# A change to a kernel

A Trainium2 kernel in raw Bass. Each change is traced through the code before it is run; then its result is given, and at the end why.

## The inputs

From the reference program:

~~~python
kernel_name = 'mk_cond_resid_d4_seqx_r4_c98ce7'
~~~

The reference program's inputs, by name, type and shape:

~~~text
x: float32 [32, 64, 1024]
itok_B_0_15: int32 [32]
itok_B_0_2: int32 [32]
itok_B_0_7: int32 [32]
L0_cond_weights: float32 [16, 64, 64]
L1_cond_W: float32 [1024, 1024]
L1_cond_lora_A: float32 [16, 1024, 16]
L1_cond_lora_B: float32 [16, 16, 1024]
L2_cond_W: float32 [1024, 1024]
L2_cond_lora_A: float32 [5, 1024, 32]
L2_cond_lora_B_w: float32 [1024, 32]
L3_cond_W: float32 [1024, 1024]
L3_cond_Wr: float32 [8, 1024]
L3_cond_A: float32 [8, 16, 1024]
L3_cond_B: float32 [8, 1024, 16]
~~~

## The kernel

This version passes the check below. Parts that the changes do not touch are left out, as marked.

~~~python
from contextlib import ExitStack
import concourse.bass as bass
from concourse import mybir
F32 = mybir.dt.float32
F32R = mybir.dt.float32r
I32 = mybir.dt.int32
U32 = mybir.dt.uint32
ALU = mybir.AluOpType
ACT = mybir.ActivationFunctionType
P = 128
BANK = 512
LANG_BIAS = 5.0
SCALE2 = 16 / 32
SCALE3 = 32.0 / 16.0
def cond_resid_kernel(nc, x, idx_adapter, idx_labeler, idx_language, w0, w1, a1, w2, a2, b2, w3, b3, out):
    B, T, D = out.shape
    _, NA, _, R1 = a1.shape
    _, NL, _, R2 = a2.shape
    E = w3.shape[2] - D - b3.shape[0]
    R3 = b3.shape[0] // E
    K = D // P
    PER = P // T
    NB = B // PER
    assert PER == 2 and K == 8 and D == 2 * BANK and E * R3 == P and NB % 2 == 0
    ER = E * R3
    C3 = ER + E
    A2C = NL * R2
    EC = C3 + A2C
    XC = D + EC
    SC = C3 + PER * (R2 + R1)
    SEG1 = 3 * R1
    SEG2 = 4 * R2
    LORA = NA * R1 // P
    ROWS = LORA + K
    F3C = 3 * P
    WIDTH_A = [F3C, F3C, D - 2 * F3C + C3]
    LABELERS = [range(3, NL), range(0), range(0, 3)]
    WIDTH = [w + R2 * len(n) for w, n in zip(WIDTH_A, LABELERS)]
    ORDER = [2, 0, 1]
    ACC_A = 3 * (K + 1)
    ACC_B = 3 * ROWS
    def f32(ap):
        return ap.bitcast(F32)
    def above(engine, semaphore, value):
        if not isinstance(value, int) or value > 0:
            engine.wait_ge(semaphore, value)
    def held(engine, value):
        if isinstance(value, int):
            return value
        register = engine.alloc_register()
        engine.reg_mov(register, value)
        return engine.snap(register)
    BASE = 16512
# ... lines 54 to 57 left out
    def at(name, shape, dtype, offset):
        return nc.alloc_sbuf_tensor_at(name, shape, dtype, offset=offset)
    def pair(name, shape, offset):
        size = 4
        for n in shape[1:]:
            size *= n
        return at(name + "_hi", shape, F32R, offset), at(name + "_lo", shape, F32R, offset + size)
    EY = [Y0, Y0 + 8 * K * WIDTH[0], Y0 + 8 * K * (WIDTH[0] + WIDTH[1])]
    W2S = pair("w2s", [P, K, D], X0)
    KH = K // 2
    HALF = 4 * KH * BANK
    MR = [at("mr_left", [P, K, BANK], F32, X0 + 2 * HALF), at("mr_right", [P, K, BANK], F32, X0)]
    TR = [at(f"tr{n + 1}", [P, KH, BANK], F32, X0 + (4 + n) * HALF) for n in range(4)]
    LOW = dict(b11=X0 + 2 * HALF, b21=X0 + 3 * HALF, b22=X0 + HALF, **{f"t{n + 1}": X0 + (4 + n) * HALF for n in range(4)})
    HIGH = dict(b11=EY[2], t1=EY[2] + HALF, t2=EY[0], b21=EY[0] + HALF, t3=EY[0] + 2 * HALF,
                b22=EY[1], t4=EY[1] + HALF)
    MO = {n: (at(f"{n}_hi", [P, KH, BANK], F32R, HIGH[n]), at(f"{n}_lo", [P, KH, BANK], F32R, LOW[n])) for n in HIGH}
    RAWOF = dict(b11=MR[0][:, 0:KH, :], b21=MR[0][:, KH:K, :], b22=MR[1][:, KH:K, :],
                 **{f"t{n + 1}": TR[n][:, :, :] for n in range(4)})
    b1stage = [pair(f"b1stage{n}", [P, BANK], X0 + 5 * HALF + 4096 * n) for n in range(3 * LORA)]
    EX = [pair(f"e{c}", [P, K, WIDTH[c]], EY[c]) for c in range(3)]
    G = [pair(f"g{c}", [P, K, WIDTH_A[c]], at_) for c, at_ in enumerate((EY[1], Z0, EY[0]))]
# ... lines 80 to 83 left out
    TBA = at("tba", [P, K, A2C], F32, Z0)
    TBC = at("tbc", [P, K, C3], F32, Z0 + 4 * K * A2C)
    W1T = [pair("w1t0", [P, K, P], Z0 + 27136), pair("w1t1", [P, K, P], Z0 + 18944)]
    raw = [at(f"raw{n}", [P, K, P], F32, R0 + 4096 * n) for n in range(2)]
    bdraw = [at(f"bdraw{s}", [P, P], F32, R0 + 8192 + 512 * s) for s in range(2)]
    BD = [pair(f"bd{s}", [P, P], R0 + 9216 + 1024 * s) for s in range(2)]
# ... lines 90 to 92 left out
    def small(name, shape, dtype=F32):
        size = 4
        for n in shape[1:]:
            size *= n
        t = at(name, shape, dtype, q[0])
        q[0] += -(-size // 32) * 32
        return t
# ... lines 100 to 119 left out
    XN = (small("xn_hi", [P, SC], F32R), small("xn_lo", [P, SC], F32R))
    GHT = [(small(f"ght{s}_hi", [P, P], F32R), small(f"ght{s}_lo", [P, P], F32R)) for s in range(2)]
# ... lines 122 to 125 left out
    S = pair("s", [P, K, SC], EY[2] + 2 * HALF)
    CS = pair("cs", [P, KH, P], EY[0] + 3 * HALF)
# ... lines 128 to 132 left out
    DS = pair("ds", [P, KH, P], after_a2 + 4 * B1C)
# ... lines 134 to 141 left out
    XA = W1T[0]
    XB = pair("xb", [P, K, P], X0)
    ost = [at(f"ost{n}", [P, BANK], F32, a) for n, a in enumerate((after_a2 + 4 * B1C, after_a2 + 4 * B1C + 2048,
                                                                 X0 + 2048, X0 + 6144))]
    def wide(t):
        return t.rearrange("p k n -> p (k n)")
    sum0 = at("sum0", [P, KH, P], F32, after_a2 + 4 * B1C + 2048)
    held_p1 = at("held_p1", [P, BANK], F32, Z0 + 27136)
    held_p5 = at("held_p5", [P, BANK], F32, Z0 + 27136 + 4096)
    XM = [[wide(CS[z][:, :, :]) for z in range(2)], [wide(XB[z][:, 0:KH, :]) for z in range(2)]]
    with ExitStack() as ctx:
        bank = [ctx.enter_context(nc.psum_tensor(f"bank{n}", [P, BANK], F32)) for n in range(8)]
        def sem(name):
            return ctx.enter_context(nc.semaphore(name))
        b1scr = nc.dram_tensor("b1scr", (NA, 3, R1, XC), F32).ap()
        b2scr = nc.dram_tensor("b2scr", (SEG2, D + C3), F32).ap()
        s_idx = sem("s_idx")
# ... lines 159 to 163 left out
        s_a1 = sem("s_a1")
        s_raw = [sem(f"s_raw{n}") for n in range(2)]
# ... lines 166 to 185 left out
        s_bdz = sem("s_bdz")
# ... lines 187 to 203 left out
        s_sum = sem("s_sum")
        s_oph = sem("s_oph")
        s_opl = sem("s_opl")
# ... lines 207 to 221 left out
        s_tg = sem("s_tg")
# ... lines 223 to 225 left out
        s_dc = sem("s_dc")
        s_top = sem("s_top")
        s_ex = sem("s_ex")
        s_gh = sem("s_gh")
        s_mix = sem("s_mix")
        s_y = sem("s_y")
# ... lines 232 to 234 left out
        NP = NB // 2
        LAST = ROWS - 1 - LORA
        OPS = 6
        PRODUCTS = 7
        PRODUCT = {n: i + 1 for i, n in enumerate(("p1", "p5", "p6", "p2", "p7", "p3", "p4"))}
        SPLIT_HI = {n: i + 1 for i, n in enumerate(("b11", "t1", "t2a", "b21a", "t2b", "b21b", "t3a", "t3b", "b22", "t4"))}
        SPLIT_LO = {n: i + 1 for i, n in enumerate(("b11", "t1a", "t2a", "t1b", "t2b", "b21a", "b21b", "t3a", "t3b", "b22", "t4"))}
        BACK_SUM = {n: i + 1 for i, n in enumerate(("t2", "t4", "t3"))}
        FRONT, BACK, WHOLE = slice(0, KH - 1), slice(KH - 1, KH), slice(0, KH)
        def formed(combination, k):
            if combination == 1:
                return k + 1
            return KH + 3 * k + dict(t3=1, t2=2, t4=3)[f"t{combination}"]
        def in_place(b1scr_rows, c):
            runs = [(0, WIDTH[2])] if c == 2 else [(0, F3C)]
            places = [(lo, hi, b1scr_rows[:, :, :, COLUMN[c] + lo:COLUMN[c] + hi]) for lo, hi in runs]
            if c == 0:
                places.append((F3C, WIDTH[0], b1scr_rows[:, :, :, D + A2COL[0]:XC]))
            return places
        TILES = ((0, 0), (0, 1), (1, 1), (1, 0))
        BA, BB, BC, BD_, YB, RT = 0, 1, 2, 3, 4, 6
        Z1, Z2 = slice(SC, SC + P), slice(SC + P, SC + 2 * P)
        BETWEEN = {(0, 6): (8, 9, 10, 11), (0, 7): (12, 13, 14, 15), (1, 4): (16, 17, 18, 19), (1, 5): (20, 21, 22, 23)}
        WARM = 18
        OUTER = 6
        COLUMN = [0, F3C, 2 * F3C]
# ... lines 261 to 263 left out
        def g_block(n):
            return ORDER[n // K], n % K
        IDENTITIES = [("g", n) if kind else ("w", n) for n in range(K) for kind in ((0, 1) if n >= 2 * F3C // P else (0,))] \
            + [("g", K + k) for k in range(3)] + [("g", 2 * K + 3 + k) for k in range(3)]
        DIAG = {it: n + 1 for n, it in enumerate(IDENTITIES)}
        def stage_bank(r, j):
            return bank[3 * (r % 2) + j]
# ... lines 271 to 273 left out
        def _(sp):
# ... lines 275 to 279 left out
            def load_chunk(m):
                c = ORDER[m]
                for h in range(2):
                    if m == 2 and h == 0:
                        sp.wait_ge(s_g3l, 2 * K)
                    ks = slice(4 * h, 4 * h + 4)
                    sp.dma_start(graw[c][:, ks, :], w3[ks, :, COLUMN[c]:COLUMN[c] + F3C].rearrange("k p n -> p k n")
                                 ).then_inc(s_g3[2 * m - 2 + h], 16)
# ... lines 288 to 294 left out
            def load_rows(r, u, src):
                if isinstance(r, int) and r < 2:
                    sp.wait_ge(s_g3l, 3 * K)
                else:
                    sp.wait_ge(s_w1l, r - 1)
                sp.dma_start(raw[u][:, :, :], src).then_inc(s_raw[u], 16)
            def w1_of(r):
                return w1[r] if isinstance(r, int) else w1[bass.ds(r, 1)].rearrange("a p k n -> p (a k) n")
            def store_lora(r):
                dst = b1scr[r * P // R1:(r + 1) * P // R1]
                for j, c in enumerate(ORDER):
                    sp.wait_ge(s_accl, ACC_A + 3 * r + j + 1)
                    for lo_, hi_, scr in in_place(dst, c):
                        for third, half in enumerate((0, 1, 0)):
                            sp.dma_start(scr[:, third], f32(b1stage[3 * r + j][half][:, lo_:hi_])).then_inc(s_b1st, 16)
# ... lines 310 to 312 left out
            sp.wait_ge(s_acc, ACC_A)
            sp.dma_start(a1raw[:, :, :, :], a1).then_inc(s_a1, 16)
            load_rows(3, 1, w1_of(3))
            store_lora(0)
# ... lines 317 to 319 left out
            with sp.Fori(3, ROWS // 2) as i:
                for u in range(2):
                    load_rows(2 * i + u, u, w1_of(2 * i + u))
            sp.wait_ge(s_idx, 48)
            def index(tile, n, count):
                return sp.value_load(tile[0:1, bass.ds(n, 1)], min_val=0, max_val=count - 1)
            def load_w0(b, s):
                for h in range(PER):
                    a = index(idx_a, PER * b + h, NA)
                    sp.dma_start(bdraw[s][h * T:(h + 1) * T, h * T:(h + 1) * T],
                                 w0[bass.ds(a, 1)].rearrange("a c d -> (a c) d")).then_inc(s_w0[s], 16)
            def load_b1s(b, s):
                for h in range(PER):
                    a = index(idx_a, PER * b + h, NA)
                    lab = index(idx_l, PER * b + h, NL)
                    rows = slice(h * SEG1, (h + 1) * SEG1)
                    for cols, scr_cols in ((slice(0, D + C3), slice(0, D + C3)),
                                           (slice(D + C3 + h * R2, D + C3 + (h + 1) * R2), bass.ds(lab * R2 + (D + C3), R2))):
                        sp.dma_start(f32(b1s[s][rows, cols]),
                                     b1scr[bass.ds(a, 1), :, :, scr_cols].rearrange("a s r c -> (a s r) c")
                                     ).then_inc(s_b1s[s], 16)
            sp.wait_ge(s_bdz, 2)
            load_w0(0, 0)
            load_w0(1, 1)
# ... lines 344 to 354 left out
            def pair_io(p, last):
                if not last:
                    for s in range(2):
                        sp.wait_ge(s_idx, 48)
                        sp.wait_ge(s_bd, 2 * p + s + 1)
                        load_w0(2 * p + 2 + s, s)
                    sp.wait_ge(s_sum, 4 * p + 4)
                    sp.wait_ge(s_opl, OPS * p + 5)
                    for s in range(2):
                        sp.dma_start(raw[s][:, :, :], x[bass.ds(2 * p + 2 + s, 1)].rearrange("a p k t -> p (a k) t")).then_inc(s_raw[s], 16)
                for n, (s, c) in enumerate(TILES):
                    sp.wait_ge(s_idx, 48)
                    if n % 2 == 0:
                        sp.wait_ge(s_ya, 2 * p + n // 2 + 1)
                    else:
                        sp.wait_ge(s_yd, 2 * p + n // 2 + 1)
                    sp.dma_start(orows[bass.ds(2 * p + s, 1)].rearrange("a t d -> (a t) d")[:, c * BANK:(c + 1) * BANK], ost[n][:, :]
                                 ).then_inc(s_st[n], 16)
                    if n % 2 and not last:
                        done = held(sp, 4 * p + n + 1)
                        sp.wait_ge(s_idx, 48)
                        sp.wait_ge(s_y, done)
                        load_b1s(2 * p + 2 + s, s)
            pair_io(0, False)
            with sp.Fori(1, NP - 1) as p:
                pair_io(p, False)
            pair_io(NP - 1, True)
            for n in range(4):
                sp.wait_ge(s_st[n], 16 * NP)
        @block.gpsimd
        def _(pool):
            nc.gpsimd.memset(ident[:, :], 0.0).then_inc(s_id, 1)
            pool.wait_ge(s_id, 1)
            nc.gpsimd.affine_select(out=ident[:, :], in_=ident[:, :], compare_op=ALU.not_equal, fill=1.0,
                                    base=0, pattern=[[-1, P]], channel_multiplier=1).then_inc(s_id, 1)
            pool.wait_ge(s_id, 2)
            def add_identities(items):
                for kind, n in items:
# ... lines 393 to 395 left out
                    else:
# ... lines 397 to 401 left out
                        blk = graw[c][:, k, (k % 3) * P:(k % 3 + 1) * P]
                    nc.gpsimd.tensor_tensor(blk, blk, ident[:, :], ALU.add).then_inc(s_diag, 1)
            def store_b2(m):
                c = ORDER[m]
                pool.wait_ge(s_accl, (K + 1) * (m + 1))
                pool.dma_start(b2scr[:, COLUMN[c]:COLUMN[c] + WIDTH_A[c]], f32(b2stage[:, 0:WIDTH_A[c]])).then_inc(s_b2st, 16)
# ... lines 408 to 412 left out
            for s in range(2):
                nc.gpsimd.memset(bdraw[s][:, :], 0.0).then_inc(s_bdz, 1)
            store_b2(2)
            def diagonal(b, s, free):
                pool.wait_ge(s_w0[s], 16 * b + 32 - 16 * s)
                nc.gpsimd.tensor_tensor(bdraw[s][:, :], bdraw[s][:, :], ident[:, :], ALU.add).then_inc(s_bdc, 1)
                there, spare = held(pool, 2 * b + 1), held(pool, free)
                pool.wait_ge(s_id, 2)
                above(pool, s_mix, spare)
                pool.wait_ge(s_bdc, there)
                nc.gpsimd.tensor_copy(BD[s][0][:, :], bdraw[s][:, :]).then_inc(s_bdc, 1)
                pool.wait_ge(s_bdc, 2 * b + 2)
                nc.gpsimd.tensor_tensor(BD[s][1][:, :], bdraw[s][:, :], f32(BD[s][0][:, :]), ALU.subtract).then_inc(s_bd, 1)
            def choose(b):
                a = [pool.value_load(idx_a[0:1, bass.ds(PER * b + h, 1)], min_val=0, max_val=NA - 1) for h in range(PER)]
                l = [pool.value_load(idx_l[0:1, bass.ds(PER * b + h, 1)], min_val=0, max_val=NL - 1) for h in range(PER)]
                return [(C3 + h * R2, R2, TBA[:, :, bass.ds(l[h] * R2, R2)]) for h in range(PER)] \
                    + [(C3 + PER * R2 + h * R1, R1, a1raw[:, bass.ds(a[h], 1), :, :].rearrange("p a k r -> p (a k) r")) for h in range(PER)]
            def take(b, chosen):
                free, there = held(pool, b), held(pool, 4 * b + 4)
                pool.wait_ge(s_id, 2)
                above(pool, s_nar, free)
                for at_, n, src in chosen:
                    nc.gpsimd.tensor_copy(S[0][:, :, at_:at_ + n], src).then_inc(s_a1c, 1)
                pool.wait_ge(s_id, 2)
                pool.wait_ge(s_a1c, there)
                for at_, n, src in chosen:
                    nc.gpsimd.tensor_tensor(S[1][:, :, at_:at_ + n], src, f32(S[0][:, :, at_:at_ + n]), ALU.subtract).then_inc(s_sel, 1)
            def combine(out_, a, b, op):
                return nc.gpsimd.tensor_tensor(out_, a, b, op).then_inc(s_tr, 1)
            def right_of(n, k):
                b12, b21, b22 = MR[1][:, k, :], MR[0][:, KH + k, :], MR[1][:, KH + k, :]
                if n == 2:
                    pool.wait_ge(s_tr, formed(1, k))
                    combine(TR[1][:, k, :], b22, TR[0][:, k, :], ALU.subtract)
                elif n == 3:
                    combine(TR[2][:, k, :], b22, b12, ALU.subtract)
                else:
                    pool.wait_ge(s_tr, formed(2, k))
                    combine(TR[3][:, k, :], b21, TR[1][:, k, :], ALU.subtract)
            def row_there(k):
                pool.wait_ge(s_ra, 4 * k + 4)
                pool.wait_ge(s_rd, 3 * k + 3)
            def first_sum(p):
                pool.wait_ge(s_raw[1], 16 * p + 16 * (ROWS // 2 + 1))
                pool.wait_ge(s_opl, OPS * p)
                nc.gpsimd.tensor_tensor(tmp[:, :, :], raw[1][:, 0:KH, :], raw[1][:, KH:K, :], ALU.add).then_inc(s_sum, 1)
            pool.wait_ge(s_b1st, 16 * 12 * LORA)
            for k in range(K - 1):
                row_there(k)
                if k < KH:
                    combine(TR[0][:, k, :], MR[1][:, k, :], MR[0][:, k, :], ALU.subtract)
                else:
                    for n in (3, 2, 4):
                        right_of(n, k - KH)
            pool.wait_ge(s_idx, 48)
            pool.wait_ge(s_bdz, 2)
            pool.wait_ge(s_a1, 16)
            r11, r12, r21, r22 = [raw[n // 2][:, n % 2 * KH:(n % 2 + 1) * KH, :] for n in range(4)]
            pool.wait_ge(s_raw[1], 16 * (ROWS // 2 + 1))
            nc.gpsimd.tensor_tensor(sum0[:, :, :], r21, r22, ALU.add).then_inc(s_sum, 1)
            diagonal(0, 0, 0)
            diagonal(1, 1, 0)
            chosen = choose(0)
            pool.wait_ge(s_acc, ACC_A + ACC_B - 2)
            pool.wait_ge(s_rd, 3 * LAST + 2)
            pool.wait_ge(s_ra, 4 * LAST + 2)
            take(0, chosen)
            pool.wait_ge(s_raw[0], 16 * (ROWS // 2 + 1))
            pool.wait_ge(s_opl, 2)
            nc.gpsimd.tensor_tensor(sum0[:, :, :], sum0[:, :, :], r11, ALU.subtract).then_inc(s_sum, 1)
            pool.wait_ge(s_acc, ACC_A + ACC_B)
            pool.wait_ge(s_sum, 2)
            nc.gpsimd.tensor_tensor(tmp[:, :, :], r12, sum0[:, :, :], ALU.subtract).then_inc(s_sum, 1)
            nc.gpsimd.memset(f32(b1s[0][:, D + C3:]), 0.0).then_inc(s_b1z, 1)
            pool.wait_ge(s_s0l, 1)
            nc.gpsimd.memset(f32(b1s[1][:, D + C3:]), 0.0).then_inc(s_b1z, 1)
            take(1, choose(1))
            pool.wait_ge(s_opl, 4)
            nc.gpsimd.tensor_tensor(r21, r11, r21, ALU.subtract).then_inc(s_sum, 1)
            def next_blocks(p):
                take(2 * p + 2, choose(2 * p + 2))
                first_sum(p + 1)
                take(2 * p + 3, choose(2 * p + 3))
                diagonal(2 * p + 2, 0, 4 * p + 2)
                diagonal(2 * p + 3, 1, 4 * p + 4)
            next_blocks(0)
            def pair_sums(p, last):
                pool.wait_ge(s_raw[0], 16 * p + 16 * (ROWS // 2 + 1))
                pool.wait_ge(s_opl, OPS * p + 2)
                nc.gpsimd.tensor_tensor(tmp[:, :, :], tmp[:, :, :], r11, ALU.subtract).then_inc(s_sum, 1)
                pool.wait_ge(s_opl, OPS * p + 3)
                nc.gpsimd.tensor_tensor(tmp[:, :, :], r12, tmp[:, :, :], ALU.subtract).then_inc(s_sum, 1)
                pool.wait_ge(s_opl, OPS * p + 4)
                nc.gpsimd.tensor_tensor(r21, r11, r21, ALU.subtract).then_inc(s_sum, 1)
                if not last:
                    next_blocks(p)
# ... lines 510 to 513 left out
        def _(act):
            def g_hi(n):
                c, k = g_block(n)
                if n < K:
                    act.wait_ge(s_gin[k], 16)
                else:
                    act.wait_ge(s_g3[2 * (n // K) - 2 + k // 4], 16)
                if ("g", n) in DIAG:
                    act.wait_ge(s_diag, DIAG["g", n])
                nc.scalar.activation(G[c][0][:, k, :], graw[c][:, k, :], ACT.Copy).then_inc(s_g3h, 1)
            def w1_hi(r, u):
                if not (isinstance(r, int) and r == 0):
                    act.wait_ge(s_acc, ACC_A + 3 * (r - 1))
                if isinstance(r, int) and r < LORA:
                    act.wait_ge(s_raw[u], 16)
                else:
                    act.wait_ge(s_diag1, r - LORA + 1)
                nc.scalar.activation(W1T[u][0][:, :, :], raw[u][:, :, :], ACT.Copy).then_inc(s_w1h, 1)
# ... lines 532 to 567 left out
            def rows_hi(r, u):
                for j in range(3):
                    act.wait_ge(s_acc, 3 * r + (ACC_A + j + 1))
                    w = WIDTH[ORDER[j]]
                    nc.scalar.activation(b1stage[3 * r + j][0][:, 0:w], stage_bank(u, j)[:, 0:w], ACT.Copy).then_inc(s_acch, 1)
            def rows_raw(r, u, chunks=(1, 2)):
                row = bass.ds(r - LORA, 1)
                for j in chunks:
                    parts = {0: ((MR[0][:, row, 0:F3C], 0, F3C), (TBA[:, row, 3 * R2:A2C], F3C, A2C - 3 * R2)),
                             1: ((MR[0][:, row, F3C:BANK], 0, BANK - F3C), (MR[1][:, row, 0:2 * F3C - BANK], BANK - F3C, 2 * F3C - BANK))}[ORDER[j]]
                    act.wait_ge(s_id, 2)
                    act.wait_ge(s_acc, 3 * r + (ACC_A + j + 1))
                    for dst, lo_, n in parts:
                        nc.scalar.activation(dst.rearrange("p a n -> p (a n)"), stage_bank(u, j)[:, lo_:lo_ + n], ACT.Copy).then_inc(s_ra, 1)
# ... lines 582 to 592 left out
            def split_hi(name, ks):
                nc.scalar.activation(MO[name][0][:, ks, :], RAWOF[name][:, ks, :], ACT.Copy).then_inc(s_mh, 1)
            def operand_hi(dst, src):
                nc.scalar.activation(dst, src, ACT.Copy).then_inc(s_oph, 1)
            def left_hi(p):
                act.wait_ge(s_raw[0], 16 * p + 16 * (ROWS // 2 + 1))
                above(act, s_add, 3 * p)
                operand_hi(XA[0][:, :, :], raw[0][:, :, :])
            def xn_hi(b, to):
                act.wait_ge(s_nar, b + 1)
                above(act, s_small, 3 * b - 2)
                nc.scalar.activation(XN[0][:, :], bank[to][:, 0:SC], ACT.Copy).then_inc(s_xnh, 1)
            def h1_t(b, s):
                act.wait_ge(s_th, 2 * b + 1)
                nc.scalar.activation(h1T[s][:, :], bank[RT + s][0:2 * SEG1, Z1], ACT.Copy).then_inc(s_hts, 1)
            def h2_t(b, s):
                act.wait_ge(s_th, 2 * b + 2)
                nc.scalar.activation(h2T[s][:, :], bank[RT + s][0:SEG2, Z2], ACT.Copy).then_inc(s_hts, 1)
            def ght_hi(b, s):
                act.wait_ge(s_tg, b + 1)
                nc.scalar.activation(GHT[s][0][:, :], bank[RT + s][:, Z1], ACT.Copy).then_inc(s_ghh, 1)
            def exp_of(b):
                act.wait_ge(s_top, b + 1)
                nc.scalar.activation(ex[:, :], top[:, 0:1], ACT.Exp, bias=top[:, 1:2], scale=-1.0).then_inc(s_ex, 1)
            def xm_hi(slot, src):
                nc.scalar.activation(XM[slot][0], src[:, :], ACT.Copy).then_inc(s_xmh, 1)
            def held_back(p, name, dst, src):
                act.wait_ge(s_wide, PRODUCTS * p + PRODUCT[name])
                nc.scalar.activation(dst[:, :], src[:, :], ACT.Copy).then_inc(s_cp, 1)
            def last_tiles_hi(p):
                act.wait_ge(s_add, 3 * p + 3)
                act.wait_ge(s_mix, 4 * p + 1)
                xm_hi(0, bank[BC])
                act.wait_ge(s_y, 4 * p + 1)
                nc.scalar.activation(ost[0][:, :], bank[YB][:, :], ACT.Copy).then_inc(s_ya, 1)
                act.wait_ge(s_wide, PRODUCTS * p + PRODUCT["p4"])
                act.wait_ge(s_mix, 4 * p + 2)
                xm_hi(1, bank[BB])
                act.wait_ge(s_y, 4 * p + 3)
                nc.scalar.activation(ost[2][:, :], bank[YB][:, :], ACT.Copy).then_inc(s_ya, 1)
            def first_pair_hi():
                act.wait_ge(s_acc, ACC_A + ACC_B - 2)
# ... lines 635 to 639 left out
                rows_raw(ROWS - 1, 1, [1])
                act.wait_ge(s_sum, 1)
                operand_hi(CS[0][:, :, :], sum0[:, :, :])
                act.wait_ge(s_rd, 3 * LAST + 1)
# ... lines 644 to 655 left out
                split_hi("t3", BACK)
                act.wait_ge(s_sum, 2)
                operand_hi(DS[0][:, :, :], sum0[:, :, :])
                act.wait_ge(s_raw[1], 16 * (ROWS // 2 + 1))
                operand_hi(XB[0][:, :, :], raw[1][:, :, :])
                act.wait_ge(s_b2st, 16 * 3)
# ... lines 662 to 666 left out
                split_hi("b22", WHOLE)
                h2_t(0, 0)
                act.wait_ge(s_sum, 4)
                operand_hi(CS[0][:, :, :], r21)
                xn_hi(1, YB)
                operand_hi(XB[0][:, 0:KH, :], tmp[:, :, :])
                act.wait_ge(s_trd, BACK_SUM["t4"])
                split_hi("t4", WHOLE)
                h1_t(1, 1)
                exp_of(0)
                act.wait_ge(s_wide, PRODUCT["p7"])
                xm_hi(0, bank[BA])
                act.wait_ge(s_b3, 16)
                nc.scalar.activation(B3[0][:, :], b3raw[:, :], ACT.Copy).then_inc(s_b3h, 1)
                h2_t(1, 1)
                left_hi(1)
                act.wait_ge(s_wide, PRODUCT["p3"])
                xm_hi(1, bank[BD_])
                ght_hi(0, 0)
                exp_of(1)
                xn_hi(2, YB + 1)
                ght_hi(1, 1)
                last_tiles_hi(0)
            def pair_hi(p, last):
                b0, b1 = 2 * p, 2 * p + 1
                made = PRODUCTS * p
                act.wait_ge(s_sum, 4 * p + 1)
                act.wait_ge(s_mix, 4 * p - 1)
                operand_hi(CS[0][:, :, :], tmp[:, :, :])
                h1_t(b0, 0)
                act.wait_ge(s_sum, 4 * p + 2)
                act.wait_ge(s_st[0], 16 * p)
                act.wait_ge(s_st[1], 16 * p)
                operand_hi(DS[0][:, :, :], tmp[:, :, :])
                held_back(p, "p1", held_p1, bank[BA])
                act.wait_ge(s_raw[1], 16 * p + 16 * (ROWS // 2 + 1))
                act.wait_ge(s_mix, 4 * p)
                act.wait_ge(s_st[2], 16 * p)
# ... lines 705 to 707 left out
                held_back(p, "p5", held_p5, bank[BC])
                act.wait_ge(s_sum, 4 * p + 4)
                operand_hi(CS[0][:, :, :], r21)
                exp_of(b0)
                xn_hi(b1, YB)
                act.wait_ge(s_sum, 4 * p + 3)
                operand_hi(XB[0][:, 0:KH, :], tmp[:, :, :])
                ght_hi(b0, 0)
                h1_t(b1, 1)
                act.wait_ge(s_wide, made + PRODUCT["p7"])
                xm_hi(0, bank[BA])
                h2_t(b1, 1)
                if not last:
                    left_hi(p + 1)
                act.wait_ge(s_wide, made + PRODUCT["p3"])
                xm_hi(1, bank[BD_])
                exp_of(b1)
# ... lines 725 to 736 left out
        def _(dve):
            V = nc.vector
            def lo(dst, src, hi, signal):
                V.tensor_tensor(dst, src, f32(hi), ALU.subtract).then_inc(signal, 1)
            def g_lo(n):
                c, k = g_block(n)
                dve.wait_ge(s_g3h, n + 1)
                lo(G[c][1][:, k, :], graw[c][:, k, :], G[c][0][:, k, :], s_g3l)
            def w1_lo(r, u):
                dve.wait_ge(s_w1h, r + 1)
                lo(W1T[u][1][:, :, :], raw[u][:, :, :], W1T[u][0][:, :, :], s_w1l)
# ... lines 748 to 777 left out
            def identity_rows(r, u):
                dve.wait_ge(s_raw[u], 8 * r + (16 - 8 * u))
                blk = raw[u][:, bass.ds(r - LORA, 1), :].rearrange("p a n -> p (a n)")
                V.tensor_tensor(blk, blk, ident[:, :], ALU.add).then_inc(s_diag1, 1)
            def rows_lo(r, u):
                for j in range(3):
                    w = WIDTH[ORDER[j]]
                    dve.wait_ge(s_acch, ACC_A + 3 * r + j + 1)
                    hi, out_ = [b1stage[3 * r + j][z][:, 0:w] for z in range(2)]
                    lo(out_, stage_bank(u, j)[:, 0:w], hi, s_accl)
            def rows_raw(r, u):
                row = bass.ds(r - LORA, 1)
                w = D - 2 * F3C
                dve.wait_ge(s_id, 2)
                dve.wait_ge(s_acc, 3 * r + (ACC_A + 1))
                for dst, lo_, n in ((TBC[:, row, :], w, C3), (TBA[:, row, 0:3 * R2], w + C3, 3 * R2), (MR[1][:, row, 2 * F3C - BANK:BANK], 0, w)):
                    V.tensor_copy(dst.rearrange("p a n -> p (a n)"), stage_bank(u, 0)[:, lo_:lo_ + n]).then_inc(s_rd, 1)
# ... lines 795 to 821 left out
            def split_lo(name, ks, hi_count):
                dve.wait_ge(s_mh, hi_count)
                lo(MO[name][1][:, ks, :], RAWOF[name][:, ks, :], MO[name][0][:, ks, :], s_ml)
            def operand_lo(dst, src, hi, count):
                dve.wait_ge(s_oph, count)
                lo(dst, src, hi, s_opl)
            def left_lo(p):
                operand_lo(XA[1][:, :, :], raw[0][:, :, :], XA[0][:, :, :], OPS * p + 1)
            def xn_lo(b, to):
                dve.wait_ge(s_xnh, b + 1)
                lo(XN[1][:, :], bank[to][:, 0:SC], XN[0][:, :], s_xnl)
            def xm_lo(slot, src, count):
                dve.wait_ge(s_xmh, count)
                lo(XM[slot][1], src[:, :], XM[slot][0], s_xml)
            def ght_lo(b, s):
                dve.wait_ge(s_ghh, b + 1)
                lo(GHT[s][1][:, :], bank[RT + s][:, Z1], GHT[s][0][:, :], s_ghl)
            STEPS = 13
            NARROW_STEPS = 2
            class Steps:
                def __init__(self, b, at_):
                    self.b, self.n = b, at_
                def then(self, ins):
                    ins.then_inc(s_dc, 1)
                    self.n += 1
                def hold(self):
                    dve.wait_ge(s_dc, self.n)
            def first_low_rank(b, s, steps):
                nar = bank[RT + s]
                dve.wait_ge(s_small, 3 * b + 1)
                for h in range(PER):
                    ts, at_ = slice(h * T, (h + 1) * T), C3 + PER * R2 + h * R1
                    steps.then(V.tensor_copy(h1c[ts, h * SEG1:h * SEG1 + 2 * R1].rearrange("p (m r) -> p m r", m=2),
                                             nar[ts, at_:at_ + R1].unsqueeze(1).to_broadcast([T, 2, R1])))
                steps.hold()
                for h in range(PER):
                    ts, at_ = slice(h * T, (h + 1) * T), C3 + PER * R2 + h * R1
                    lo(h1c[ts, h * SEG1 + 2 * R1:(h + 1) * SEG1], nar[ts, at_:at_ + R1], h1c[ts, h * SEG1:h * SEG1 + R1], s_h1c)
            def second_low_rank(b, s, steps):
                nar = bank[RT + s]
                dve.wait_ge(s_small, 3 * b + 2)
                for h in range(PER):
                    ts, at_ = slice(h * T, (h + 1) * T), C3 + h * R2
                    steps.then(V.tensor_scalar(h2c[ts, 0:3, :], nar[ts, at_:at_ + R2].unsqueeze(1).to_broadcast([T, 3, R2]),
                                               SCALE2, None, ALU.mult))
                steps.hold()
                for h in range(PER):
                    ts, at_ = slice(h * T, (h + 1) * T), C3 + h * R2
                    V.scalar_tensor_tensor(h2c[ts, 3, :], nar[ts, at_:at_ + R2], SCALE2, f32(h2c[ts, 0, :]),
                                           ALU.mult, ALU.subtract).then_inc(s_h2c, 1)
            def route(b, s, steps):
                nar = bank[RT + s]
                dve.wait_ge(s_small, 3 * b + 3)
                steps.then(V.tensor_tensor(lg[:, :], nar[:, ER:C3], bias[:, bass.ds(b, 1), :].rearrange("p a e -> p (a e)"), ALU.add))
                logits_there, top_there = held(dve, steps.n), held(dve, b + 1)
                dve.wait_ge(s_id, 2)
                dve.wait_ge(s_dc, logits_there)
                V.max(top[:, :], lg[:, :]).then_inc(s_top, 1)
                dve.wait_ge(s_id, 2)
                dve.wait_ge(s_top, top_there)
                steps.then(V.max_index(topi[:, :], top[:, :], lg[:, :]))
                steps.hold()
                steps.then(V.tensor_copy(topf[:, :], topi[:, 0:2]))
            def gates(b, s, steps):
                nar = bank[RT + s]
                dve.wait_ge(s_ex, b + 1)
                steps.then(V.tensor_scalar(den[:, :], ex[:, :], 1.0, 1.0 / SCALE3, ALU.add, ALU.mult))
                steps.hold()
                steps.then(V.reciprocal(gw[:, 0:1], den[:, :]))
                steps.hold()
                steps.then(V.tensor_tensor(gw[:, 1:2], gw[:, 0:1], ex[:, :], ALU.mult))
                steps.hold()
                for m in range(2):
                    steps.then(V.tensor_scalar(gm[:, m, :], iota[:, :], topf[:, m:m + 1], gw[:, m:m + 1], ALU.is_equal, ALU.mult))
                steps.hold()
                steps.then(V.tensor_tensor(gate[:, :], gm[:, 0, :], gm[:, 1, :], ALU.add))
                steps.hold()
                V.tensor_tensor(gh[:, :, :], nar[:, 0:ER].rearrange("p (e r) -> p e r", e=E),
                                gate[:, :].unsqueeze(2).to_broadcast([P, E, R3]), ALU.mult).then_inc(s_gh, 1)
            def sum_p1(p):
                dve.wait_ge(s_wide, PRODUCTS * p + PRODUCT["p6"])
                dve.wait_ge(s_cp, 2 * p + 1)
                V.tensor_tensor(bank[BB][:, :], bank[BB][:, :], held_p1[:, :], ALU.add).then_inc(s_add, 1)
            def sum_p5(p):
                dve.wait_ge(s_add, 3 * p + 1)
                dve.wait_ge(s_cp, 2 * p + 2)
                V.tensor_tensor(bank[BD_][:, :], bank[BB][:, :], held_p5[:, :], ALU.add).then_inc(s_add, 1)
            def sum_p7(p):
                dve.wait_ge(s_wide, PRODUCTS * p + PRODUCT["p7"])
                V.tensor_tensor(bank[BC][:, :], bank[BB][:, :], held_p5[:, :], ALU.add).then_inc(s_add, 1)
            def last_tiles_lo(p):
                xm_lo(0, bank[BC], 4 * p + 3)
                xm_lo(1, bank[BB], 4 * p + 4)
                for n in (1, 3):
                    dve.wait_ge(s_y, 4 * p + n + 1)
                    V.tensor_copy(ost[n][:, :], bank[YB + 1][:, :]).then_inc(s_yd, 1)
            def back_sum(n, a, b):
                row = slice(KH - 1, KH)
                V.tensor_tensor(TR[n - 1][:, row, :], a, b, ALU.subtract).then_inc(s_trd, 1)
            def first_pair_lo(steps):
# ... lines 922 to 942 left out
                split_lo("b21", FRONT, SPLIT_HI["b21a"])
                dve.wait_ge(s_sum, 3)
                operand_lo(DS[1][:, :, :], sum0[:, :, :], DS[0][:, :, :], 3)
                split_lo("b21", BACK, SPLIT_HI["b21b"])
# ... lines 947 to 953 left out
                split_lo("t3", FRONT, SPLIT_HI["t3a"])
                second_low_rank(0, 0, steps)
                sum_p1(0)
                split_lo("t3", BACK, SPLIT_HI["t3b"])
                sum_p5(0)
                operand_lo(CS[1][:, :, :], r21, CS[0][:, :, :], 5)
                split_lo("b22", WHOLE, SPLIT_HI["b22"])
                xn_lo(1, YB)
                operand_lo(XB[1][:, 0:KH, :], tmp[:, :, :], XB[0][:, 0:KH, :], 6)
                first_low_rank(1, 1, steps)
                split_lo("t4", WHOLE, SPLIT_HI["t4"])
                route(0, 0, steps)
                sum_p7(0)
                gates(0, 0, steps)
                second_low_rank(1, 1, steps)
                xm_lo(0, bank[BA], 1)
                dve.wait_ge(s_b3h, 1)
                lo(B3[1][:, :], b3raw[:, :], B3[0][:, :], s_b3l)
                left_lo(1)
                xm_lo(1, bank[BD_], 2)
                ght_lo(0, 0)
                route(1, 1, steps)
                gates(1, 1, steps)
                xn_lo(2, YB + 1)
                ght_lo(1, 1)
                last_tiles_lo(0)
            def pair_lo(p, last, steps):
                b0, b1 = 2 * p, 2 * p + 1
                ops = OPS * p
                operand_lo(CS[1][:, :, :], tmp[:, :, :], CS[0][:, :, :], ops + 2)
                first_low_rank(b0, 0, steps)
                operand_lo(DS[1][:, :, :], tmp[:, :, :], DS[0][:, :, :], ops + 3)
# ... lines 986 to 1014 left out
        def _(pe):
            TERMS = ((0, 0), (0, 1), (1, 0))
            def product(to, ob, c, ks):
                w = WIDTH_A[c]
                for k in ks:
                    if ob < K:
                        terms = [(W2S[a][:, k, ob * P:(ob + 1) * P], z) for a, z in TERMS]
                    else:
                        terms = [(B2X[z][:, k, :], z) for z in range(2)]
                    for n, (lhs, z) in enumerate(terms):
                        ins = nc.tensor.matmul(to[:, 0:w], lhs, G[c][z][:, k, 0:w], start=(k == 0 and n == 0),
                                               stop=(k == K - 1 and n == len(terms) - 1), skip_group_check=True)
                return ins
# ... lines 1028 to 1073 left out
            def narrow(b, left, to):
                pe.wait_ge(s_sel, 4 * b + 4)
                if isinstance(b, int) and b == 0:
                    pe.wait_ge(s_s0l, 1)
                above(pe, s_xnl, b)
                for k in range(K):
                    for a, z in TERMS:
                        ins = nc.tensor.matmul(bank[to][:, 0:SC], left[a][:, k, :], S[z][:, k, :], start=(k == 0 and (a, z) == TERMS[0]),
                                               stop=(k == K - 1 and (a, z) == TERMS[-1]), skip_group_check=True)
                ins.then_inc(s_nar, 1)
            LEFT = dict(p1=(XA, 0), p5=(CS, 0), p6=(DS, 0), p2=(XA, KH), p7=(CS, 0), p3=(XB, 0), p4=(XB, KH))
            RIGHT = dict(p1="b11", p5="t1", p6="t2", p2="b21", p7="t3", p3="b22", p4="t4")
            TO = dict(p1=BA, p5=BC, p6=BB, p2=BA, p7=BB, p3=BD_, p4=BB)
            OPENS = ("p1", "p5", "p6")
            def part(name, lo_, hi_):
                (left, k0), right, to = LEFT[name], MO[RIGHT[name]], bank[TO[name]]
                for n in range(lo_, hi_):
                    k, (a, z) = n // 3, TERMS[n % 3]
                    ins = nc.tensor.matmul(to[:, :], left[a][:, k0 + k, :], right[z][:, k, :], start=(name in OPENS and n == 0),
                                           stop=(n == 3 * KH - 1), skip_group_check=True)
                if hi_ == 3 * KH:
                    ins.then_inc(s_wide, 1)
            def mixed(b, s):
                pe.wait_ge(s_bd, b + 1)
                pe.wait_ge(s_xnl, b + 1)
                for a, z in TERMS:
                    ins = nc.tensor.matmul(bank[RT + s][:, 0:SC], BD[s][a][:, :], XN[z][:, :], start=(a, z) == TERMS[0],
                                           stop=(a, z) == TERMS[-1], skip_group_check=True)
                ins.then_inc(s_small, 1)
            def h1_across(b, s):
                pe.wait_ge(s_h1c, 2 * b + 2)
                nc.tensor.matmul(bank[RT + s][0:2 * SEG1, Z1], f32(h1c[:, :]), ident[:, :], is_transpose=True, start=False, stop=True,
                                 skip_group_check=True).then_inc(s_th, 1)
            def h1_into(b, s, p):
                pe.wait_ge(s_hts, 2 * b + 1)
                pe.wait_ge(s_b1s[s], 64 * p + 64)
                nc.tensor.matmul(bank[RT + s][:, 0:C3 + PER * R2], h1T[s][:, :], b1s[s][:, D:], start=False, stop=True,
                                 skip_group_check=True).then_inc(s_small, 1)
            def h2_across(b, s):
                pe.wait_ge(s_h2c, 2 * b + 2)
                nc.tensor.matmul(bank[RT + s][0:SEG2, Z2], f32(h2c[:, :, :]).rearrange("p m r -> p (m r)"), ident[:, :], is_transpose=True,
                                 start=False, stop=True, skip_group_check=True).then_inc(s_th, 1)
            def h2_into(b, s):
                pe.wait_ge(s_hts, 2 * b + 2)
                nc.tensor.matmul(bank[RT + s][:, 0:C3], h2T[s][:, :], b2s[:, D:D + C3], start=False, stop=True,
                                 skip_group_check=True).then_inc(s_small, 1)
            def gated_across(b, s):
                pe.wait_ge(s_gh, b + 1)
                nc.tensor.transpose(bank[RT + s][:, Z1], gh[:, :, :].rearrange("p e r -> p (e r)"), ident[:, :]).then_inc(s_tg, 1)
            def tile(p, n, first, last):
                s, c = TILES[n]
                to, cols = bank[YB + n % 2], slice(c * BANK, (c + 1) * BANK)
                above(pe, s_yd if n % 2 else s_ya, 2 * p + n // 2)
                if n == 1 and not last:
                    pe.wait_ge(s_xnl, 2 * p + 3)
                pe.wait_ge(s_xml, 4 * p + n + 1)
                for a, z in TERMS:
                    ins = nc.tensor.matmul(to[:, :], BD[s][a][:, :], XM[n % 2][z], start=(a, z) == TERMS[0], stop=False, skip_group_check=True)
                ins.then_inc(s_mix, 1)
                nc.tensor.matmul(to[:, :], h1T[s][:, :], b1s[s][:, cols], start=False, stop=False, skip_group_check=True)
                nc.tensor.matmul(to[:, :], h2T[s][:, :], b2s[:, cols], start=False, stop=False, skip_group_check=True)
                pe.wait_ge(s_ghl, 2 * p + s + 1)
                if first and n == 0:
                    pe.wait_ge(s_b3l, 1)
                for a, z in TERMS:
                    ins = nc.tensor.matmul(to[:, :], GHT[s][a][:, :], B3[z][:, cols], start=False, stop=(a, z) == TERMS[-1], skip_group_check=True)
                ins.then_inc(s_y, 1)
            def first_pair_products():
                def there(split):
                    pe.wait_ge(s_ml, SPLIT_LO[split])
                part("p1", 0, 12)
                pe.wait_ge(s_opl, 2)
                there("t1a")
                part("p5", 0, 9)
                there("t1b")
                part("p5", 9, 12)
                narrow(0, XA, YB)
                pe.wait_ge(s_opl, 3)
                there("t2b")
                part("p6", 0, 5)
# ... lines 1154 to 1161 left out
                part("p2", 5, 12)
                pe.wait_ge(s_opl, 4)
                h2_across(0, 0)
                narrow(1, XB, YB)
                pe.wait_ge(s_b2s, 16)
                h2_into(0, 0)
                pe.wait_ge(s_add, 2)
                pe.wait_ge(s_opl, 5)
                there("t3b")
                part("p7", 0, 6)
                mixed(1, 1)
                part("p7", 6, 12)
                pe.wait_ge(s_opl, 6)
                there("b22")
                h1_across(1, 1)
                part("p3", 0, 6)
                h1_into(1, 1, 0)
                part("p3", 6, 12)
                pe.wait_ge(s_add, 3)
                there("t4")
                h2_across(1, 1)
                part("p4", 0, 8)
                gated_across(0, 0)
                h2_into(1, 1)
                part("p4", 8, 12)
                pe.wait_ge(s_opl, 7)
                narrow(2, XA, YB + 1)
                tile(0, 0, True, False)
                gated_across(1, 1)
                for n in range(1, 4):
                    tile(0, n, True, False)
            def pair_products(p, last):
                b0, b1 = 2 * p, 2 * p + 1
                part("p1", 0, 5)
                mixed(b0, 0)
                part("p1", 5, 11)
                h1_across(b0, 0)
                part("p1", 11, 12)
                pe.wait_ge(s_opl, OPS * p + 2)
                part("p5", 0, 4)
                h1_into(b0, 0, p)
                part("p5", 4, 11)
                h2_across(b0, 0)
                part("p5", 11, 12)
                pe.wait_ge(s_opl, OPS * p + 3)
                part("p6", 0, 4)
                h2_into(b0, 0)
                part("p6", 4, 12)
                pe.wait_ge(s_opl, OPS * p + 4)
                narrow(b1, XB, YB)
                pe.wait_ge(s_cp, 2 * p + 1)
# ... lines 1213 to 1216 left out
                pe.wait_ge(s_add, 3 * p + 2)
                pe.wait_ge(s_opl, OPS * p + 5)
                part("p7", 0, 3)
                h1_across(b1, 1)
                part("p7", 3, 8)
                h1_into(b1, 1, p)
                part("p7", 8, 12)
                pe.wait_ge(s_opl, OPS * p + 6)
                part("p3", 0, 3)
                h2_across(b1, 1)
# ... lines 1227 to 1231 left out
                if not last:
                    pe.wait_ge(s_opl, OPS * p + 7)
                    narrow(b0 + 2, XA, YB + 1)
                gated_across(b1, 1)
# ... lines 1236 to 1239 left out
            pe.wait_ge(s_ml, SPLIT_LO["b11"])
            pe.wait_ge(s_opl, 1)
            nc.tensor.matmul(bank[BD_][:, :], XA[0][:, 0, :], MO["b11"][0][:, 0, :], start=True, stop=True, skip_group_check=True)
            first_pair_products()
# ... lines 1244 to 1246 left out
_OUTS = [((32, 64, 1024), "float32")]
def lay_out(x, itok_B_0_15, itok_B_0_2, itok_B_0_7, L0_cond_weights, L1_cond_W, L1_cond_lora_A, L1_cond_lora_B,
            L2_cond_W, L2_cond_lora_A, L2_cond_lora_B_w, L3_cond_W, L3_cond_Wr, L3_cond_A, L3_cond_B):
    import numpy as _np
    def blocks(a):
        return a.reshape(-1, P, a.shape[1] // P, P).transpose(0, 3, 2, 1)
    def front(a):
        return a.reshape(a.shape[0], -1, P, a.shape[2]).transpose(2, 0, 1, 3)
    D = x.shape[2]
# ... lines 1256 to 1268 left out
def kernel(**inputs):
# ... lines 1270 to 1275 left out
    for name, a in lay_out(**{n: _np.asarray(v) for n, v in inputs.items()}):
        a = _np.ascontiguousarray(a)
        arrays[f"in_{name}_dram"] = a
        args.append(nc.dram_tensor(f"in_{name}_dram", a.shape, _mybir.dt.from_np(a.dtype), kind="ExternalInput").ap())
    for i, (shape, dtype) in enumerate(_OUTS):
        dt = _mybir.dt.from_np(_np.dtype(dtype))
        args.append(nc.dram_tensor(f"out_{i}_dram", shape, dt, kind="ExternalOutput").ap())
# ... lines 1283 to 1286 left out
~~~

## The check

Each version is built for the chip and then run in the instruction-level simulator with its race detector on. The run must end, and the outputs must be finite and agree with the reference within bounds. A version can fail by a data race, a semaphore race, a deadlock, NaN or inf, wrong values, a read of memory that it has not written, or a refusal by the build. The simulator fills memory that was never written with NaN and refuses most reads of bytes that still belong to an earlier tile. The race detector takes semaphore waits and drains, with what follows from them, as order. Queue order serves between TensorE's matmuls and transposes, except in the row-tile case below; on another engine it does not order a compute instruction's write after an earlier compute instruction's read, whatever the distance. It also counts as data races, when nothing orders them, two engines on one PSUM bank and 32-partition quadrant, reads included; two matmuls from different row tiles of one tiling mode into one bank and quadrant; and two Pool instructions in which different Q7 cores both read or both write the same 16 partitions, the cores being counted from each operand's start partition. A wait on an engine's compute instruction covers its earlier compute instructions. Most reads of SBUF or PSUM bytes last written under another tensor's name are refused, padding included.

## Change 1, to the kernel above

~~~diff
--- before.py
+++ after.py
@@ -363,6 +363,11 @@
                     for s in range(2):
                         sp.dma_start(raw[s][:, :, :], x[bass.ds(2 * p + 2 + s, 1)].rearrange("a p k t -> p (a k) t")).then_inc(s_raw[s], 16)
                 for n, (s, c) in enumerate(TILES):
+                    if n % 2 and not last:
+                        done = held(sp, 4 * p + n + 1)
+                        sp.wait_ge(s_idx, 48)
+                        sp.wait_ge(s_y, done)
+                        load_b1s(2 * p + 2 + s, s)
                     sp.wait_ge(s_idx, 48)
                     if n % 2 == 0:
                         sp.wait_ge(s_ya, 2 * p + n // 2 + 1)
@@ -370,11 +375,6 @@
                         sp.wait_ge(s_yd, 2 * p + n // 2 + 1)
                     sp.dma_start(orows[bass.ds(2 * p + s, 1)].rearrange("a t d -> (a t) d")[:, c * BANK:(c + 1) * BANK], ost[n][:, :]
                                  ).then_inc(s_st[n], 16)
-                    if n % 2 and not last:
-                        done = held(sp, 4 * p + n + 1)
-                        sp.wait_ge(s_idx, 48)
-                        sp.wait_ge(s_y, done)
-                        load_b1s(2 * p + 2 + s, s)
             pair_io(0, False)
             with sp.Fori(1, NP - 1) as p:
                 pair_io(p, False)
@@ -458,21 +458,22 @@
                 pool.wait_ge(s_opl, OPS * p)
                 nc.gpsimd.tensor_tensor(tmp[:, :, :], raw[1][:, 0:KH, :], raw[1][:, KH:K, :], ALU.add).then_inc(s_sum, 1)
             pool.wait_ge(s_b1st, 16 * 12 * LORA)
+            pool.wait_ge(s_idx, 48)
+            pool.wait_ge(s_bdz, 2)
+            pool.wait_ge(s_a1, 16)
+            r11, r12, r21, r22 = [raw[n // 2][:, n % 2 * KH:(n % 2 + 1) * KH, :] for n in range(4)]
             for k in range(K - 1):
+                if k == K - 2:
+                    diagonal(0, 0, 0)
+                    diagonal(1, 1, 0)
+                    pool.wait_ge(s_raw[1], 16 * (ROWS // 2 + 1))
+                    nc.gpsimd.tensor_tensor(sum0[:, :, :], r21, r22, ALU.add).then_inc(s_sum, 1)
                 row_there(k)
                 if k < KH:
                     combine(TR[0][:, k, :], MR[1][:, k, :], MR[0][:, k, :], ALU.subtract)
                 else:
                     for n in (3, 2, 4):
                         right_of(n, k - KH)
-            pool.wait_ge(s_idx, 48)
-            pool.wait_ge(s_bdz, 2)
-            pool.wait_ge(s_a1, 16)
-            r11, r12, r21, r22 = [raw[n // 2][:, n % 2 * KH:(n % 2 + 1) * KH, :] for n in range(4)]
-            pool.wait_ge(s_raw[1], 16 * (ROWS // 2 + 1))
-            nc.gpsimd.tensor_tensor(sum0[:, :, :], r21, r22, ALU.add).then_inc(s_sum, 1)
-            diagonal(0, 0, 0)
-            diagonal(1, 1, 0)
             chosen = choose(0)
             pool.wait_ge(s_acc, ACC_A + ACC_B - 2)
             pool.wait_ge(s_rd, 3 * LAST + 2)
@@ -673,17 +674,17 @@
                 act.wait_ge(s_trd, BACK_SUM["t4"])
                 split_hi("t4", WHOLE)
                 h1_t(1, 1)
+                h2_t(1, 1)
+                left_hi(1)
                 exp_of(0)
                 act.wait_ge(s_wide, PRODUCT["p7"])
                 xm_hi(0, bank[BA])
                 act.wait_ge(s_b3, 16)
                 nc.scalar.activation(B3[0][:, :], b3raw[:, :], ACT.Copy).then_inc(s_b3h, 1)
-                h2_t(1, 1)
-                left_hi(1)
                 act.wait_ge(s_wide, PRODUCT["p3"])
                 xm_hi(1, bank[BD_])
+                exp_of(1)
                 ght_hi(0, 0)
-                exp_of(1)
                 xn_hi(2, YB + 1)
                 ght_hi(1, 1)
                 last_tiles_hi(0)
@@ -960,20 +961,20 @@
                 split_lo("b22", WHOLE, SPLIT_HI["b22"])
                 xn_lo(1, YB)
                 operand_lo(XB[1][:, 0:KH, :], tmp[:, :, :], XB[0][:, 0:KH, :], 6)
+                sum_p7(0)
                 first_low_rank(1, 1, steps)
                 split_lo("t4", WHOLE, SPLIT_HI["t4"])
+                second_low_rank(1, 1, steps)
                 route(0, 0, steps)
-                sum_p7(0)
                 gates(0, 0, steps)
-                second_low_rank(1, 1, steps)
+                left_lo(1)
                 xm_lo(0, bank[BA], 1)
                 dve.wait_ge(s_b3h, 1)
                 lo(B3[1][:, :], b3raw[:, :], B3[0][:, :], s_b3l)
-                left_lo(1)
+                route(1, 1, steps)
                 xm_lo(1, bank[BD_], 2)
+                gates(1, 1, steps)
                 ght_lo(0, 0)
-                route(1, 1, steps)
-                gates(1, 1, steps)
                 xn_lo(2, YB + 1)
                 ght_lo(1, 1)
                 last_tiles_lo(0)
@@ -1168,24 +1169,25 @@
                 pe.wait_ge(s_add, 2)
                 pe.wait_ge(s_opl, 5)
                 there("t3b")
-                part("p7", 0, 6)
+                part("p7", 0, 9)
                 mixed(1, 1)
-                part("p7", 6, 12)
+                part("p7", 9, 12)
                 pe.wait_ge(s_opl, 6)
                 there("b22")
+                part("p3", 0, 4)
                 h1_across(1, 1)
-                part("p3", 0, 6)
+                part("p3", 4, 10)
                 h1_into(1, 1, 0)
-                part("p3", 6, 12)
+                part("p3", 10, 12)
                 pe.wait_ge(s_add, 3)
                 there("t4")
+                part("p4", 0, 6)
                 h2_across(1, 1)
-                part("p4", 0, 8)
+                part("p4", 6, 12)
+                pe.wait_ge(s_opl, 7)
+                h2_into(1, 1)
+                narrow(2, XA, YB + 1)
                 gated_across(0, 0)
-                h2_into(1, 1)
-                part("p4", 8, 12)
-                pe.wait_ge(s_opl, 7)
-                narrow(2, XA, YB + 1)
                 tile(0, 0, True, False)
                 gated_across(1, 1)
                 for n in range(1, 4):
~~~

### Trace

1. The diff, hunk by hunk.
- SP `pair_io`: the b1s reload for n = 1 and 3 moves ahead of the `ost[n]` store; s_y, s_b1s, s_st, s_ya, s_yd.
- Pool start: the s_idx, s_bdz and s_a1 waits move before the row loop; `diagonal(0)`, `diagonal(1)` and the first `sum0` move to before row k = 6; BD, bdraw, sum0, s_bd, s_sum.
- ACT `first_pair_hi`: `h2_t(1, 1)` and `left_hi(1)` move ahead of `exp_of(0)`; `exp_of(1)` moves ahead of `ght_hi(0, 0)`; XA, ex, GHT.
- DVE `first_pair_lo`: `sum_p7`, `second_low_rank(1)`, `left_lo(1)` and `route(1)` move earlier; `gates(1)` moves ahead of `ght_lo(0, 0)`; gh, XA, lg, top.
- PE `first_pair_products`: small matmuls change position; `h2_into(1, 1)` and `narrow(2)` now precede `gated_across(0, 0)`.

2. SP. Can the earlier `sp.wait_ge(s_y, done)` block a store that the wait needs? For p = 0, n = 1, done = 2. Tile 1 needs s_xnl 3 and s_xml 2. The x load that feeds narrow(2) is issued earlier in the same `pair_io`. `ost[1]` is copied by DVE after s_y 2 and needs no store of this pair. For n = 3, done = 4; tile 3 needs s_yd 1, which is a DVE copy and no store. The b1s buffer is `s`: tiles 0 and 1 use s = 0, tiles 2 and 3 use s = 1, so s_y 2 and 4 still cover all their readers. A middle p uses 4p + 2 and 4p + 4 in the same way, and the last pair skips the load. This hunk closes.

3. Pool. Before row 6 it now waits `s_w0[s]` (32, then 16 for b = 0 and 1 by `16 * b + 32 - 16 * s`: 32 and 32), then `s_raw[1]` for x. SP issues the w0 loads after its row loop, with only s_idx and s_bdz printed before them; the lines issuing the first x load are left out. Printed row loads depend on s_w1l, which comes from DVE, ACT and PE and not from s_tr. No cycle appears in the printed lines. `r21` and `r22` are now defined before their use, and both are views of raw. All Pool operands begin at partition 0, so core ownership is unchanged.

4. Did a reader rely on s_sum 1 to cover the row-6 combinations, which now come after that increment? The ACT splits of t2 and t3 FRONT are in lines 644 to 655, left out, so that cannot be settled. The printed t4 split follows `act.wait_ge(s_sum, 4)`, a later Pool instruction, so its rows 0 to 2 are covered.

5. Progress of the new first-pair order. s_small counts mixed(0) = 1, h1_into(0) = 2, h2_into(0) = 3, mixed(1) = 4, h1_into(1) = 5, h2_into(1) = 6.
- DVE `sum_p7` waits for s_wide 5; PE reaches it through mixed(1), whose s_xnl 2 DVE gave earlier.
- `second_low_rank(1)` needs s_small 5, hence s_hts 3 from ACT `h1_t(1)`, which needs `h1_across(1)` and so `first_low_rank(1)`, earlier on DVE.
- PE `h2_across(1)` has s_add 3 and split t4 before it, both already given on DVE.
- ACT `left_hi(1)` needs raw[0] at the second x load, which SP issues after s_sum 4 and s_opl 5; both come earlier.
- `gates(0)` needs s_ex 1, which follows `left_hi(1)` on ACT and s_top 1 from `route(0)`.
- `route(1)` needs s_small 6; `h2_into(1)` follows `pe.wait_ge(s_opl, 7)`, and `left_lo(1)` precedes `route(1)`.
- `gates(1)` needs s_ex 2; `exp_of(1)` needs s_top 2 from `route(1)`.
Then PE `gated_across(0)`, ACT `ght_hi(0)` and DVE `ght_lo(0)` can follow. No deadlock shows here.

6. XA. `left_hi(1)` overwrites the operand of p1, p2 and narrow(0). It retains `above(act, s_add, 3 * p)`, here s_add 3, which follows s_wide 5 and thus p2 (4) and its predecessors. `left_lo(1)` follows through s_oph 7. This closes.

7. The single buffers ex, top, lg and topf. Does `exp_of(1)` overwrite ex under `gates(0)`? It waits for s_top 2, whose V.max follows `gates(0)` on DVE, so the wait covers those reads. Does `route(1)` overwrite top under `exp_of(0)`? `gates(0)` waited for s_ex 1 before it. lg is read by max and max_index, and `route(0)` holds after max_index. topf is rewritten in `route(1)` after the holds in `gates(0)`. These close.

8. The single buffer gh. `gates(b)` writes `V.tensor_tensor(gh[:, :, :], ...)`, and `gated_across(b)` reads `gh[:, :, :]` with `nc.tensor.transpose`, incrementing s_tg. The index b selects no second copy. What orders the `gates(1)` write after the `gated_across(0)` read?
- Before the change, DVE ran `ght_lo(0, 0)` first: it waits for s_ghh 1, which ACT gives after `act.wait_ge(s_tg, b + 1)`. ACT also ran `exp_of(1)` after `ght_hi(0, 0)`, so s_ex 2 gave that order as well. PE's `h2_into(1, 1)`, counted in s_small 6, stood after `gated_across(0, 0)` too.
- After the change, DVE reaches `gates(1)` with s_small 6, s_top 2, s_xmh 2, s_b3h 1, s_oph 7 and s_ex 2. The PE instruction behind s_small 6 is `h2_into(1, 1)`, now followed by `narrow(2, XA, YB + 1)` and only then `gated_across(0, 0)`. ACT gives s_ex 2 before its s_tg 1 wait. s_xmh 2 rests on s_wide p3, older still.
All three former chains are gone.

9. Could a direct wait inside `gates(1)` repair the order? It waits `s_ex`, then only holds on s_dc, DVE's own counter. `gated_across(0)` waits for s_gh 1 only, so it orders itself after the first write and not against the second. PE must still run narrow(2), 24 matmuls gated by s_sel 12, while DVE goes ahead. The Trainium skill's architecture page states that engines run in parallel and synchronize only through semaphores; no such path links this read and write. gh is thus written by DVE while PE may read it. If the write wins, block 0 takes block 1's gates as well.

10. Remaining places. The PSUM bank RT + 1 uses of block 1 keep their s_small and s_th chains: `route(1)` reads after s_small 6. `gated_across(0)` writes Z1 of bank RT, and `gates(0)` finished reading that bank before s_gh 1. `xn_hi(2)` still waits for s_nar 3 and s_small 4, and its bank YB + 1 is next written by tile 1, which waits for s_xnl 3.

11. Weighing. Step 4 stays undecided behind left-out lines. Step 8 is established on the printed lines for every schedule: the second gh write and the first gh transpose are unordered, and the detector judges by missing order. Any wrong values would be a consequence. The forecast is a data race on gh between VectorE and TensorE in the first pair.

Verdict before the run: it fails with a data race (chance of passing: 3 in 100).

### Result

The version failed with a data race.

~~~text
RaceCondition: Single-core race (core 0)
WRITE(gh_149) without proper synchronization with prior op READ(gh_149) which is PE instruction #1534, but this WRITE is only synchronized with PE instructions through #1509.
Prior Instruction I-4442 :  PE Matmult wait:S[s_gh]>=1 out=[dt.float32@bank6_set+232:[[512, 128], [1, 128]]] in=[dt.float32@ident_125_set:[[128, 128], [1, 128]], dt.float32@gh_149_set:[[128, 128], [1, 128]]] start_tensor_calc=True stop_tensor_calc=True is_transpose=True tile_size=(128, 128) tile_position=(0, 0)  update:S[s_tg]++1
Current Instruction I-2690 : DVE TensorTensor wait:S[s_dc]>=26 out=[dt.float32@gh_149_set:[[128, 128], [1, 128]]] in=[dt.float32@bank7_set:[[512, 128], [1, 128]], dt.float32@gate_138_set:[[8, 128], [1, 8], [0, 16]]] op=AluOpType.mult  update:S[s_gh]++1
~~~

## Trying a fix

Step 8 found this fault. The WRITE(gh_149), I-2690 on DVE, is the multiply of `gates(1, 1, steps)`; the READ, PE #1534 with `S[s_gh]>=1`, is `gated_across(0, 0)`. DVE is covered only through PE #1509. The repair must make DVE wait for `s_tg` 1 before that write.

~~~diff
--- before.py
+++ after.py
@@ -974,4 +974,5 @@
                 route(1, 1, steps)
                 xm_lo(1, bank[BD_], 2)
+                dve.wait_ge(s_tg, 1)
                 gates(1, 1, steps)
                 ght_lo(0, 0)
~~~

The first transpose raises `s_tg` on completion, so the wait orders its read of `gh` before the second write. The new risk is a cycle, but `h2_into(1, 1)`, `narrow(2, XA, YB + 1)` and `gated_across(0, 0)` need only earlier DVE work. The second `s_tg` increment needs `s_gh` 2, after this wait. A hidden fault could remain, mainly behind left-out lines; the printed later uses of GHT, ex and the banks look ordered, so passing is likely. Chance of passing: 88 in 100.

The patched version passed the check.

The run confirms that the wait orders the second `gh` write after the first transpose and that no further fault shows in the check; the patched version was not run on a chip. The patch cures the fault and keeps every move of the change. It gives up overlap of the earlier steps of `gates(1)` with `narrow(2, XA, YB + 1)`; a wait directly before the `gh` write would hold back only that write and what follows it on DVE. The wait need not be on `s_tg` itself, as the text before the run has it: `s_ghh` 1, which ACT gives after its own wait for `s_tg` 1, would order the write as well.

## Why change 1 failed

The check's rule decides: semaphore waits and drains, with what follows from them, order engines. Before the change, `ght_lo(0, 0)` on DVE, `exp_of(1)` behind `ght_hi(0, 0)` on ACT and `h2_into(1, 1)` behind `gated_across(0, 0)` on PE each protected `gh`. On a chip the fault is real: the Trainium skill's architecture page calls unsynchronized concurrent access to the same memory a hazard.

The trace in hindsight. The forecast was right, with the right cause. Step 8 decided it, and step 9 closed the search inside `gates`.

Step 3 contradicts itself in "32, then 16 for b = 0 and 1": the expression gives 32 for (0, 0) and 16 + 32 - 16 = 32 for (1, 1), as its own end says.

Steps 3 and 4 rested partly on left-out lines: the first x load and the FRONT splits of t2 and t3. The patched version keeps the Pool, SP, ACT and PE orders of the change, so their doubts close for the check.

To carry over. When work around a single buffer shared by several blocks is reordered, on one engine or on several, list every chain from the last read of the old block to the next write; moving unrelated waits can remove all of them, although each hunk keeps its own data ready.
